# A change to a kernel

A Trainium2 kernel in Tile. Each change is traced through the code before it is run; then its result is given, and at the end why.

## The inputs

From the reference program:

~~~python
kernel_name = 'mk_sandwich_d2_jaxref_r8_d8c273'
~~~

The reference program's inputs, by name, type and shape:

~~~text
L0_attn_x: float32 [4, 1024, 128]
L0_attn_time_decay: float32 [128]
L0_attn_time_first: float32 [128]
L0_attn_time_shift: float32 [1, 1, 128]
L0_attn_Wk: float32 [128, 128]
L0_attn_Wv: float32 [128, 128]
L0_attn_Wr: float32 [128, 128]
L0_attn_Wck: float32 [512, 128]
L0_attn_Wcv: float32 [128, 512]
L0_attn_Wcr: float32 [128, 128]
L0_attn_ln1_w: float32 [128]
L0_attn_ln1_b: float32 [128]
L0_attn_ln2_w: float32 [128]
L0_attn_ln2_b: float32 [128]
L0_ffn_w_gate: float32 [16, 128]
L0_ffn_w1_e: float32 [16, 64, 128]
L0_ffn_w3_e: float32 [16, 64, 128]
L0_ffn_w2_e: float32 [16, 128, 64]
L0_ffn_w1_s: float32 [128, 128]
L0_ffn_w3_s: float32 [128, 128]
L0_ffn_w2_s: float32 [128, 128]
L1_attn_Wq: float32 [128, 128]
L1_attn_Wk: float32 [128, 128]
L1_attn_Wv: float32 [128, 128]
L1_attn_Wbeta: float32 [128, 32]
L1_attn_bbeta: float32 [32]
L1_attn_Wo: float32 [128, 128]
L1_attn_bo: float32 [128]
L1_attn_ln_gamma: float32 [128]
L1_attn_ln_beta: float32 [128]
L1_ffn_attn_norm_w: float32 [128]
L1_ffn_ffn_norm_w: float32 [128]
L1_ffn_wq: float32 [128, 128]
L1_ffn_wk: float32 [32, 128]
L1_ffn_wv: float32 [32, 128]
L1_ffn_wo: float32 [128, 128]
L1_ffn_gate_w: float32 [8, 128]
L1_ffn_expert_w: float32 [8, 128, 128]
~~~

## The kernel

This version passes the check below. Parts that the changes do not touch are left out, as marked.

~~~python
from collections import deque
from contextlib import ExitStack
import numpy as np
import concourse.bass as bass
import concourse.tile as tile
from concourse import mybir
from concourse.masks import make_causal_mask, make_identity
from concourse._compat import with_exitstack
FP = mybir.dt.float32
BF = mybir.dt.bfloat16
AF = mybir.ActivationFunctionType
ALU = mybir.AluOpType
AX = mybir.AxisListType
PSUM = bass.MemoryType.PSUM
P = 128
NB = 4
T = 1024
CH = 512
NH = T // CH
NBLK = T // P
MASKED = -1.0e30
VECS = [
    "time_first", "time_shift", "ln1_w", "ln1_b", "ln2_w", "ln2_b", "bo", "ln_gamma",
    "ln_beta", "attn_norm_w", "ffn_norm_w", "bbeta0", "bbeta1",
]
VI = {n: i for i, n in enumerate(VECS)}
def r3(ap, a):
    return ap.rearrange("p (a b) -> p a b", a=a)
@with_exitstack
def sandwich(ctx: ExitStack, tc: tile.TileContext, x, vecs, cmats, rope, wa, wb, wc, wd, out):
    nc = tc.nc
    const = ctx.enter_context(tc.tile_pool(name="const", bufs=1))
    dram = ctx.enter_context(tc.tile_pool(name="dram", bufs=2, space=bass.MemoryType.DRAM))
    for_a = ExitStack()
    pa = for_a.enter_context(tc.tile_pool(name="pa", bufs=1, side="left"))
    pb = ctx.enter_context(tc.tile_pool(name="pb", bufs=1, side="right"))
    nc.scalar.preload_act_table_set("natural_log_exp_and_others")
    cm = const.tile([P, 3 * P + 64], FP, name="cm")
    nc.sync.dma_start(out=cm, in_=cmats)
    center, mean, selden = (cm[:, i * P : (i + 1) * P] for i in range(3))
    into = r3(cm[:, 3 * P :], 2)
    vt = const.tile([P, len(VECS)], FP, name="vt")
    nc.sync.dma_start(out=vt, in_=vecs)
    def vec(name):
        i = VI[name]
        return vt[:, i : i + 1]
    xT = [const.tile([P, T], FP, name=f"xT{b}") for b in range(NB)]
    means = const.tile([P, NB, NBLK], FP, name="means")
    xtok = {}
    def load_x(b, h):
        xt = pa.tile([P, 4, P], FP, tag="xtok", name="xtok", bufs=2)
        nc.sync.dma_start(out=xt, in_=x[b, h * CH : (h + 1) * CH, :].rearrange("(n p) c -> p n c", p=P))
        xtok[b, h] = xt
    load_x(0, 0)
    wat = pa.tile([P, 12, P], FP, name="wat", bufs=1)
    nc.sync.dma_start(out=wat, in_=wa.rearrange("p (a b) -> p a b", a=12))
    load_x(0, 1)
    wbt = pb.tile([P, 3 * 1024 + 3 * 128 + 16], FP, name="wbt")
    nc.sync.dma_start(out=wbt, in_=wb)
    wct = const.tile([P, 4 * P + 32], FP, name="wct", bufs=1)
    nc.sync.dma_start(out=wct, in_=wc)
    ident = const.tile([P, P], FP, name="ident")
    make_identity(nc, ident)
    def filled(val, name):
        t = const.tile([P, 1], FP, name=name)
        nc.gpsimd.memset(t, val)
        return t
    one = filled(1.0, "one")
    eps5 = filled(1e-5, "eps5")
    eps6 = filled(1e-6, "eps6")
    eps10 = filled(1e-10, "eps10")
    eps11 = filled(1e-11, "eps11")
    class Room:
        def __init__(self, pool, stage, bufs, sbuf=None, own=""):
            self.pool, self.stage, self.bufs, self.sbuf, self.own = pool, stage, bufs, sbuf, own
        def __call__(self, shape, name, dt=FP):
            return self.pool.tile(shape, dt, tag="mm" + self.stage, name=name, bufs=self.bufs)
        def scratch(self, tag, shape=(P, CH), bufs=2):
            return self.sbuf.tile(list(shape), FP, tag=tag + self.own, name=tag, bufs=bufs)
    def chunk(h):
        return slice(h * CH, (h + 1) * CH)
    def rstd(var, eps, scale=1.0, to=None):
        r = var if to is None else to
        nc.scalar.activation(r, var, AF.Ln, bias=eps, scale=scale)
        nc.scalar.activation(r, r, AF.Exp, scale=-0.5)
        return r
    def mean_square(pp, src, bias=0.0):
        sq = pp.scratch("rs")
        nc.scalar.activation(sq, src, AF.Square, bias=bias)
        return project(pp, mean, sq, "ln_v")
    def mean_square_steps(pp, src):
        sq = pp.scratch("rs")
        nc.scalar.activation(sq, src, AF.Square)
        yield
        ps = project(pp, mean, sq, "ln_v")
        yield
        return ps
    def sigmoid(dst, src, plus=0.0):
        nc.vector.tensor_scalar(dst, src, plus, -41.0, ALU.add, ALU.max)
        nc.scalar.activation(dst, dst, AF.Exp, scale=-1.0)
        nc.scalar.activation(dst, dst, AF.Ln, bias=one)
        nc.scalar.activation(dst, dst, AF.Exp, scale=-1.0)
    def project(pp, lhsT, rhs, name):
        ps = pp([P, CH], name)
        nc.tensor.matmul(ps, lhsT=lhsT, rhs=rhs, start=True, stop=True)
        return ps
    def topk(vals, nb, n_e, k, restart, pool):
        v8 = pool.tile([P, nb, 8], FP, name="v8")
        for n in range(nb):
            nc.vector.max(out=v8[:, n, :], in_=vals[:, n, :])
        yield
        shape = [P, nb, n_e]
        thr = v8[:, :, k - 1 : k].to_broadcast(shape)
        sel = pool.tile(shape, FP, name="sel")
        nc.vector.tensor_tensor(sel, vals, thr, op=ALU.is_gt)
        eq = pool.tile(shape, FP, name="eq")
        nc.vector.tensor_tensor(eq, vals, thr, op=ALU.is_equal)
        left = pool.tile([P, nb, 1], FP, name="left")
        yield
        nc.vector.tensor_reduce(left, sel, AX.X, ALU.add)
        nc.vector.tensor_scalar(left, left, -1.0, float(k), ALU.mult, ALU.add)
        nth = pool.tile(shape, FP, name="nth")
        flat = "p n e -> p (n e)"
        nc.vector.tensor_tensor_scan(
            nth.rearrange(flat), restart.rearrange(flat), eq.rearrange(flat), 0.0,
            op0=ALU.mult, op1=ALU.add,
        )
        yield
        nc.vector.tensor_tensor(nth, nth, left.to_broadcast(shape), op=ALU.is_le)
        nc.vector.tensor_mul(eq, eq, nth)
        nc.vector.tensor_add(sel, sel, eq)
        return sel
    def restarts(nb, n_e, pool, name):
        t = pool.tile([P, nb, n_e], FP, name=name, bufs=1)
        nc.gpsimd.memset(t, 1.0)
        nc.gpsimd.memset(t[:, :, 0:1], 0.0)
        return t
    def normalized(w, nb, n_e, plus, pool):
        s = pool.tile([P, nb, 1], FP, name="wsum")
        nc.vector.tensor_reduce(s, w, AX.X, ALU.add)
        if plus:
            nc.vector.tensor_scalar_add(s, s, plus)
        nc.vector.reciprocal(s, s)
        nc.vector.tensor_mul(w, w, s.to_broadcast([P, nb, n_e]))
    nfirst = const.tile([P, 1], FP, name="nfirst")
    nc.gpsimd.tensor_scalar_mul(nfirst, vec("time_first"), -1.0)
    def stage_a(b, pp):
        own = pp.own
        ts = vec("time_shift")
        def buf(tag, shape=(P, CH), bufs=1):
            return pa.tile(list(shape), FP, tag=tag + own, name=tag, bufs=bufs)
        x1 = buf("x1", (P, T))
        h2 = buf("h2", (P, T + 1))
        carry = buf("carry", (P, 4), 2)
        nc.gpsimd.tensor_copy(carry[:, 0:1], ts)
        nc.gpsimd.memset(carry[:, 1:2], 0.0)
        nc.gpsimd.memset(carry[:, 2:3], 1.0)
        nc.gpsimd.memset(carry[:, 3:4], 0.0)
        def chained(tag, which):
            t = buf(tag, (P, CH + 1))
            nc.gpsimd.tensor_copy(t[:, 0:1], carry[:, which : which + 1])
            return t
        def keep(t, which, h):
            if h + 1 < NH:
                nc.gpsimd.tensor_copy(carry[:, which : which + 1], t[:, CH : CH + 1])
        def sigmoid_steps(dst, src, plus=0.0):
            nc.vector.tensor_scalar(dst, src, plus, -41.0, ALU.add, ALU.max)
            yield
            nc.scalar.activation(dst, dst, AF.Exp, scale=-1.0)
            nc.scalar.activation(dst, dst, AF.Ln, bias=one)
            nc.scalar.activation(dst, dst, AF.Exp, scale=-1.0)
            yield
        for h in range(NH):
            c = chunk(h)
            if (b, h) not in xtok:
                load_x(b, h)
            xt = xtok[b, h]
            at = means[:, b, h * 4 : h * 4 + 4]
            nc.vector.tensor_reduce(at, xt, AX.X, ALU.add)
            nc.vector.tensor_scalar_mul(at, at, 1.0 / P)
            nc.gpsimd.tensor_sub(xt, xt, at.unsqueeze(2).to_broadcast([P, 4, P]))
# ... lines 182 to 201 left out
            nc.gpsimd.tensor_sub(xxx, hs[:, 1:], hs[:, :CH])
            nc.vector.scalar_tensor_tensor(xxx, xxx, ts, hs[:, 1:], op0=ALU.mult, op1=ALU.add)
            yield
            k, v, r = buf("k"), buf("v"), buf("r")
# ... lines 206 to 220 left out
            yield
            nc.vector.tensor_tensor_scan(ss[:, 1:], d, ss[:, 1:], ss[:, 0:1], op0=ALU.mult, op1=ALU.add)
            keep(ss, 2, h)
            yield from later_r
# ... lines 225 to 236 left out
            aa = chained("aa", 3)
            nc.vector.tensor_tensor_scan(aa[:, 1:], e1, e2, aa[:, 0:1], op0=ALU.mult, op1=ALU.add)
            keep(aa, 3, h)
            yield
# ... lines 241 to 260 left out
        for h in range(NH):
# ... lines 262 to 264 left out
            nc.gpsimd.tensor_sub(xx2, h2[:, c], now)
            nc.vector.scalar_tensor_tensor(xx2, xx2, ts, now, op0=ALU.mult, op1=ALU.add)
            yield
            rc = buf("r")
# ... lines 269 to 271 left out
            for j in range(4):
                kc = pa.tile([P, CH], FP, tag="kc", name="kc", bufs=4)
# ... lines 274 to 292 left out
    tri = pb.tile([P, 4, 4], FP, name="tri")
# ... lines 294 to 302 left out
    def centered(w3d, n, pool, name):
        m = pool.tile([P, n, 1], FP, name=name, bufs=1)
        nc.vector.tensor_reduce(m, w3d, AX.X, ALU.add)
        nc.vector.tensor_scalar_mul(m, m, 1.0 / P)
        nc.gpsimd.tensor_sub(w3d, w3d, m.to_broadcast([P, n, P]))
# ... lines 308 to 310 left out
    def gates_b(b, pp):
        n1 = []
        ready_b[b] = n1, dram.tile([16, 8, T], FP, tag="rows", name="rows")
        for h in range(NH):
# ... lines 315 to 317 left out
            n1.append(pb.tile([P, CH], FP, tag="n1", name="n1", bufs=2))
# ... lines 319 to 327 left out
        s = pb.tile([P, NBLK, 16], FP, name="s")
# ... lines 329 to 336 left out
        hi = pb.tile([P, NBLK * 4, 2], FP, name="hi")
        lo = pb.tile([P, NBLK * 4, 2], FP, name="lo")
# ... lines 339 to 342 left out
        best = pb.tile([P, NBLK * 4], FP, name="best")
        nc.vector.tensor_max(best, hi[:, :, 0], hi[:, :, 1])
        second = pb.tile([P, NBLK * 4], FP, name="second")
        nc.vector.tensor_tensor(second, hi[:, :, 0], hi[:, :, 1], op=ALU.min)
        other = pb.tile([P, NBLK * 4], FP, name="other")
# ... lines 348 to 354 left out
        gt = pb.tile(shape, FP, name="gt")
        nc.vector.tensor_tensor(gt, theirs, mine, op=ALU.is_gt)
        ge = pb.tile(shape, FP, name="ge")
# ... lines 358 to 361 left out
        allowed = pb.tile([P, NBLK, 4], FP, name="allowed")
        nc.vector.tensor_reduce(allowed, gt, AX.X, ALU.add)
        nc.vector.tensor_single_scalar(allowed, allowed, 2.0, op=ALU.is_lt)
        masked = pb.tile([P, NBLK, 16], FP, name="masked")
# ... lines 366 to 373 left out
        for h in range(NH):
# ... lines 375 to 378 left out
            comb = pb.tile([16, CH], FP, tag="gate", name="comb", bufs=3)
# ... lines 380 to 385 left out
    def gate_of(b, h, j):
        gate = pb.tile([P, CH], FP, tag="gate", name="gate", bufs=3)
        rows = ready_b[b][1].rearrange("(c e) k t -> c (e k) t", e=2)
        nc.sync.dma_start(out=gate, in_=rows[j][:, chunk(h)].unsqueeze(1).to_broadcast([16, 8, CH]))
        return gate
    def stage_b(b, h, pp, bank_y):
        n1, c = ready_b[b][0][h], chunk(h)
        order = [8, 0, 1, 2, 3, 4, 5, 6, 7]
        py = bank_y([P, CH], "y")
        pgs, pups, acts, sigs = {}, {}, {}, {}
        gates = {j: gate_of(b, h, j) for j in range(3)}
        for n in range(len(order) + 3):
# ... lines 398 to 400 left out
            if n - 1 in acts:
                g = sigs[n - 1] = pb.tile([P, CH], FP, tag="g", name="g", bufs=2)
# ... lines 403 to 409 left out
            if n < len(order):
                acts[n] = pb.tile([P, CH], FP, tag="hid", name="hid", bufs=4)
# ... lines 412 to 434 left out
    wrot = const.tile([P, 2, P], FP, name="wrot", bufs=1)
# ... lines 436 to 440 left out
    wbrep = const.tile([P, 2, P], FP, name="wbrep", bufs=1)
# ... lines 442 to 447 left out
    gcenter = const.tile([P, P], FP, name="gcenter", bufs=1)
    nc.vector.tensor_scalar_mul(gcenter, center, vec("ln_gamma"))
    less = const.tile([P, 2], FP, name="less", bufs=1)
    with tc.tile_pool(name="pp0", bufs=1, space=PSUM) as pp0:
        for i, name in enumerate(("bo", "ln_beta")):
            ps = pp0.tile([P, 1], FP, name="less_ps", bufs=1)
# ... lines 454 to 457 left out
    LAG = 8
    def wait_for_it():
        for _ in range(LAG):
            yield
    def stage_c(b, pp, banks=None, then=None):
        own = {"n": 0}
        def state(i):
            if banks is None:
                return pc.tile([P, CH], FP, tag=f"st{i}", name=f"st{i}")
            tags = ["qs", "st0", "qs", "st1", "qs", "beta0", "qs", "st0", "qs", "st1", "beta1", "phi0"]
            tag = tags[own["n"] % len(tags)]
            own["n"] += 1
            return pc.tile([P, CH], FP, tag=tag, name=f"st{i}", bufs={"qs": 5, "st0": 2, "st1": 2}.get(tag, 1))
        behind_c = pc.tile([P, 2, 9], FP, tag="behind_c", name="behind_c")
        for h in range(NH):
            c = chunk(h)
            n2 = pc.tile([P, CH], FP, tag="n2", name="n2", bufs=1)
            if banks is None:
                phi = [pc.tile([P, CH], FP, tag=f"phi{i}", name=f"phi{i}", bufs=1) for i in range(2)]
                beta = [pc.tile([P, CH], FP, tag=f"beta{i}", name=f"beta{i}", bufs=1) for i in range(2)]
            else:
                phi = [
                    banks.tile([P, CH], FP, tag="q", name="q_phi"),
                    pc.tile([P, CH], FP, tag="phi1", name="phi1", bufs=1),
                ]
                beta = [banks.tile([P, CH], FP, tag=f"beta{i}", name=f"beta{i}_ps") for i in range(2)]
            turn = [pc.tile([P, CH], FP, tag="vrep", name=f"turn{i}", bufs=3) for i in range(2)]
# ... lines 485 to 493 left out
            v = pc.tile([P, CH], FP, tag="o", name="v")
            nc.scalar.copy(v, pv)
            yield
            rows = dram.tile([P, CH], FP, tag="v", name="v_rows")
            nc.sync.dma_start(out=rows, in_=v)
            by_e = rows.rearrange("(h e) t -> e h t", e=8)
            for i in range(2):
                straight = project(pp, wqk[i], n2, "qk_ps")
                yield
                u = pc.tile([P, CH], FP, tag="kv", name="u")
                w = pc.tile([P, CH], FP, tag="kv", name="w")
                nc.vector.tensor_mul(u, straight, turn[0])
                turned = project(pp, wrot[:, i, :], n2, "rot_ps")
                yield
                nc.vector.tensor_mul(w, turned, turn[1])
                if banks is None:
                    pbt = project(pp, wbrep[:, i, :], n2, "beta_ps")
# ... lines 511 to 514 left out
                nc.gpsimd.tensor_add(u, u, w)
                nc.vector.tensor_scalar(beta[i], pbt, vec(f"bbeta{i}"), -41.0, ALU.add, ALU.max)
                yield
                nc.vector.tensor_scalar_min(w, u, 0.0)
# ... lines 519 to 523 left out
                yield
                nc.vector.scalar_tensor_tensor(phi[i], u, 0.0, w, op0=ALU.max, op1=ALU.add)
                nc.vector.tensor_scalar(beta[i], beta[i], 0.001, 0.999, ALU.max, ALU.min)
                yield
# ... lines 528 to 530 left out
            def fetch(e):
                values[e] = pc.tile([P, CH], FP, tag="vrep", name="vrep", bufs=3)
                nc.sync.dma_start(out=values[e], in_=by_e[e].unsqueeze(1).to_broadcast([16, 8, CH]))
            def keyed(e):
                kvs[e] = pc.tile([P, CH], FP, tag="kv", name="kv")
                nc.gpsimd.tensor_mul(kvs[e], values.pop(e), k)
            def scan(e, i):
                if i == 0:
                    sts[e] = [state(m) for m in range(2)]
                before = behind_c[:, i, e : e + 1]
                nc.vector.tensor_tensor_scan(
                    sts[e][i], beta[i], kvs[e], before if h else 0.0, op0=ALU.mult, op1=ALU.add,
                )
            def add(e):
                s0, s1 = sts.pop(e)
                if h + 1 < NH:
                    for i, st in enumerate((s0, s1)):
                        nc.scalar.copy(behind_c[:, i, e : e + 1], st[:, CH - 1 : CH])
                if banks is None:
                    sums_e[e] = [pc.tile([P, CH], FP, tag="qs", name="qs", bufs=5)]
                    nc.gpsimd.tensor_add(sums_e[e][0], s0, s1)
                else:
                    sums_e[e] = [s0, s1]
            def times_q(e):
                for s_ in sums_e[e]:
                    nc.vector.tensor_mul(s_, s_, q)
# ... lines 557 to 559 left out
            for n, e in enumerate(order + [None, None, None]):
                if n + 1 < len(order):
                    keyed(order[n + 1])
                if e is not None:
                    scan(e, 0)
                    yield
# ... lines 566 to 569 left out
                if 1 <= n <= len(order):
                    add(order[n - 1])
                yield
                if 2 <= n <= len(order) + 1:
                    times_q(order[n - 2])
                yield
                if n == 3:
# ... lines 577 to 581 left out
                    qz = pc.tile([P, CH], FP, tag="qz", name="qz", bufs=1)
                    nc.scalar.activation(qz, den, AF.Ln, bias=eps6)
                    nc.scalar.activation(qz, qz, AF.Exp, scale=-1.0)
                if n in ((7, 11) if banks is None else (6, 10)):
# ... lines 586 to 595 left out
                    o = pc.tile([P, CH], FP, tag="o", name="o")
# ... lines 597 to 603 left out
            hh = pc.tile([P, CH], FP, tag="kv", name="hh")
            nc.vector.scalar_tensor_tensor(hh, po, bo_c, n2, op0=ALU.add, op1=ALU.add)
            yield
            var = yield from mean_square_steps(pp, hh)
# ... lines 608 to 613 left out
            ho = pc.tile([P, CH], FP, tag="kv", name="ho")
# ... lines 615 to 620 left out
            yield
            yield
            nc.gpsimd.tensor_add(xT[b][:, c], xT[b][:, c], ho)
            yield
            if then is not None:
                yield from then(b, h)
    def whole(steps):
        for _ in steps:
            pass
    pp_c = ctx.enter_context(tc.tile_pool(name="pp1c", bufs=1, space=PSUM))
    banks_b, banks_a, banks_q = ExitStack(), ExitStack(), ExitStack()
    pp_b = banks_b.enter_context(tc.tile_pool(name="pp1b", bufs=1, space=PSUM))
    pp_a = banks_a.enter_context(tc.tile_pool(name="pp1a", bufs=1, space=PSUM))
    SIDE, BEHIND = 3, 12
    rooms_a = [Room(pp_a, "a", 3, pa, f"_{i}") for i in range(SIDE)]
    room_b = Room(pp_b, "b", 3, pb)
    running, waiting = [], list(range(NB))
    count = 0
    while running or waiting:
        if waiting and (len(running) == 0 or (len(running) < SIDE and count >= BEHIND)):
            b = waiting.pop(0)
            running.append(stage_a(b, rooms_a[b % SIDE]))
            count = 0
        running = [g for g in running if not next(g, True)]
        count += 1
    banks_a.close()
    for_a.close()
    pc = ctx.enter_context(tc.tile_pool(name="pc", bufs=2, side="left", reuse_waits="tile"))
    room_c = Room(pp_c, "c", 2, pc)
    pp_q = banks_q.enter_context(tc.tile_pool(name="pp1q", bufs=1, space=PSUM, reuse_waits="tile"))
    whole(gates_b(0, room_b))
    for h in range(NH):
        whole(stage_b(0, h, room_b, room_b))
    whole(stage_c(0, room_c, pp_q))
    pk = ctx.enter_context(tc.tile_pool(name="pk", bufs=1, side="left", reuse_waits="tile"))
    pe = ctx.enter_context(tc.tile_pool(name="pe", bufs=2, side="left", reuse_waits="tile"))
    room_f, room_m = room_c, Room(pp_c, "c", 2, pb)
    wdt = pk.tile([P, 128 + 32 + 32 + 128 + 8], FP, name="wdt")
    nc.sync.dma_start(out=wdt, in_=wd[:, 0:328])
    identb = pk.tile([P, P], BF, name="identb")
    nc.gpsimd.tensor_copy(identb, ident)
    later = pk.tile([P, 4, P], BF, name="later")
    m = pe.tile([P, P], FP, tag="a", name="m", bufs=1)
    make_causal_mask(nc, m, MASKED)
    for k in range(4):
        nc.gpsimd.tensor_copy(later[:, k, :], m)
    wv_d, wo_d, wgate_d = wdt[:, 160:192], wdt[:, 192:320], wdt[:, 320:328]
    restart8 = restarts(4, 8, pk, "restart8")
    QSCALE = float(1.0 / np.sqrt(8).astype(np.float32))
    KROWS, ROWS = 72, 75
    keys_r = [pk.tile([P, 4, CH], BF, name=f"keys_r{i}") for i in range(3)]
    for kr in keys_r:
        nc.gpsimd.memset(kr[64:128], -1.0)
    def parts3(dst, src):
        nc.gpsimd.tensor_sub(src, src, dst[:, 0])
        nc.gpsimd.tensor_copy(dst[:, 1], src)
        nc.gpsimd.tensor_sub(dst[:, 2], src, dst[:, 1])
    def keys_of(b, h):
        return keys_r[(b * NH + h) % 3]
    QT = 2 * P
    n3s, qrs, vas, drams, sums, pavs = {}, {}, {}, {}, {}, {}
    held = deque()
    behind_it = deque()
    moving = deque()
    now, due = [0], []
    def later_on(ticks, fn):
        due.append((now[0] + ticks, fn))
    def heads(b, h):
        c = chunk(h)
        if h == 0:
            vas[b] = pe.tile([P, NBLK, 4, 32], FP, tag="va", name="va")
            nc.gpsimd.memset(vas[b], 0.0)
            nc.gpsimd.memset(vas[b][:, :, :, 8:9], 1.0)
            drams[b] = (
                dram.tile([T // QT, 3, P, QT], BF, tag="dq", name="dq"),
                dram.tile([NH, 3, 32, CH], BF, tag="dk", name="dk"),
            )
        dq, dk = drams[b]
        n3 = n3s[b, h] = pe.tile([P, CH], FP, tag="n3", name="n3", bufs=4)
        a = pe.tile([P, CH], FP, tag="a", name="a", bufs=1)
        var = yield from mean_square_steps(room_f, xT[b][:, c])
        rs = rstd(var, eps5, to=room_f.scratch("rs"))
        both = rstd(var, eps11, scale=1.0 + 1e-6)
        yield
        nc.gpsimd.tensor_mul(n3, xT[b][:, c], rs)
        nc.vector.scalar_tensor_tensor(a, xT[b][:, c], vec("attn_norm_w"), both, op0=ALU.mult, op1=ALU.mult)
        yield
        for w, n, scale, to, name in (
            (wdt[:, 128:160], 32, 1.0, [dk[h]], "k"), (wdt[:, 0:128], P, QSCALE, [dq[2 * h], dq[2 * h + 1]], "q"),
        ):
            ps = room_f([n, CH], name + "_ps")
            nc.tensor.matmul(ps, lhsT=w, rhs=a, start=True, stop=True)
            yield
            whole_ = pe.tile([n, CH], FP, tag="whole", name=name + "w", bufs=1)
            part = pe.tile([n, 3, CH], BF, tag="part", name=name + "p", bufs=1)
            nc.scalar.activation(part[:, 0], ps, AF.Copy, scale=scale)
            nc.scalar.activation(whole_, ps, AF.Copy, scale=scale)
            yield
            parts3(part, whole_)
            yield
            yield
            for n_, to_ in enumerate(to):
                of_ = slice(n_ * CH // len(to), (n_ + 1) * CH // len(to))
                nc.sync.dma_start(out=to_.rearrange("i p t -> p i t"), in_=part[:, :, of_])
            yield
        pv = room_f([P, 4, 32], "v_ps")
        for j in range(4):
            nc.tensor.matmul(pv[:, j, :], lhsT=a[:, j * P : (j + 1) * P], rhs=wv_d, start=True, stop=True)
        yield
        for j in range(4):
            nc.vector.tensor_copy(vas[b][:, h * 4 + j, :, 0:8], r3(pv[:, j, :], 4))
        yield
    def spread_keys(b, h):
        for i in range(3):
            for j in range(3):
                nc.sync.dma_start(
                    out=keys_of(b, h)[3 * i + j : KROWS : 9].rearrange("r g t -> r (g t)"),
                    in_=drams[b][1][h, j].rearrange("(d g) t -> d (g t)", d=8),
                )
            yield
    def spread_queries(b, n):
        qr = qrs[b, n] = pe.tile([P, 16, QT], BF, tag="qr", name="qr", bufs=3)
        for i in range(3):
            for j in range(3):
                nc.sync.dma_start(
                    out=qr[3 * i + j : KROWS : 9].rearrange("r h t -> r (h t)"),
                    in_=drams[b][0][n, i].rearrange("(d h) t -> d (h t)", d=8),
                )
                if j < 2:
                    yield
            yield
    def maxima(b, i):
        qr = qrs[b, i // 2]
        tb = slice(i % 2 * P, (i % 2 + 1) * P)
        half = i // 4
        n_s = (i % 4 + 1) * P
        in_bank = CH // n_s
        ms = pe.tile([P, 2, 16], FP, tag="ms", name="ms", bufs=3)
        def late(h0):
            sc = to_max([P, CH], "sm")
            view = r3(sc[:, : in_bank * n_s], in_bank)
            for k in range(in_bank):
                h = h0 + k
                nc.tensor.matmul(
                    view[:, k, :], lhsT=qr[0:KROWS, h, tb], rhs=keys_of(b, half)[0:KROWS, h // 4, 0:n_s],
                    start=(k == 0), stop=False, skip_group_check=True,
                )
            nc.tensor.matmul(
                view[:, :, n_s - P :], lhsT=identb, rhs=later[:, :in_bank, :], start=False, stop=True,
                skip_group_check=True,
            )
            nc.vector.tensor_reduce(ms[:, 0, h0 : h0 + in_bank], view, AX.X, ALU.max)
        def early(h):
            sc = to_max([P, CH], "sm")
            nc.tensor.matmul(
                sc, lhsT=qr[0:KROWS, h, tb], rhs=keys_of(b, 0)[0:KROWS, h // 4, :], start=True, stop=True
            )
            nc.vector.tensor_reduce(ms[:, 1, h : h + 1], sc, AX.X, ALU.max)
        def rows():
            mp = pe.tile([P, 3, 16], BF, tag="mp", name="mp", bufs=3)
            left = pe.tile([P, 16], FP, tag="ml", name="ml", bufs=3)
            top = ms[:, 0]
            if half:
                nc.vector.tensor_max(top, top, ms[:, 1])
            nc.vector.tensor_copy(mp[:, 0], top)
            nc.vector.tensor_sub(left, top, mp[:, 0])
            nc.vector.tensor_copy(mp[:, 1], left)
            nc.vector.tensor_sub(mp[:, 2], left, mp[:, 1])
            def turned():
                pm = to_max([48, P], "m_ps", BF)
                nc.tensor.transpose(pm, mp.rearrange("p i h -> p (i h)"), identb)
                def kept():
                    mt = pe.tile([48, P], BF, tag="mt", name="mt", bufs=3)
                    nc.vector.tensor_copy(mt, pm)
                    def placed():
                        for k in range(3):
                            nc.sync.dma_start(
                                out=qr[KROWS + k : KROWS + k + 1, :, tb], in_=mt[16 * k : 16 * k + 16, :]
                            )
                    later_on(3, placed)
                later_on(1, kept)
            later_on(5, turned)
        units = [lambda h0=h0: late(h0) for h0 in range(0, 16, in_bank)]
        if half:
            units += [lambda h=h: early(h) for h in range(16)]
        return units + [rows]
    def weighted(b, i):
        qr, va = qrs[b, i // 2], vas[b]
        tb = slice(i % 2 * P, (i % 2 + 1) * P)
        ta = slice(i % 4 * P, (i % 4 + 1) * P)
        def products():
            for _ in range(4):
                j, g, pr = held.popleft()[1:]
                if (j, g) == (0, 0):
                    pavs[b, i] = pp([P, CH], "av")
                nc.tensor.matmul(
                    pavs[b, i][32 * g : 32 * g + 32, :], lhsT=va[:, j, g, :], rhs=pr, start=(j == 0), stop=(j == i),
                )
            if j == i:
                later_on(1, finish)
        def unit(j, g):
            sc = scores([P, CH], "sc")
            nc.tensor.matmul(
                sc, lhsT=keys_of(b, j // 4)[0:ROWS, g, j % 4 * P : (j % 4 + 1) * P], rhs=qr[0:ROWS, 4 * g : 4 * g + 4, tb],
                start=True, stop=True,
            )
            pr = pd.tile([P, CH], FP, tag="pr", name="pr", bufs=9)
            nc.scalar.activation(pr, sc, AF.Exp)
            if j == i:
                every = r3(pr, 4)
                nc.gpsimd.affine_select(
                    out=every, in_=every, compare_op=ALU.is_ge, fill=0.0, base=0,
                    pattern=[[0, 4], [1, P]], channel_multiplier=-1,
                )
            held.append((products, j, g, pr))
            if len(held) > 6:
                held[0][0]()
        def finish():
            av = pd.tile([P, CH], FP, tag="avs", name="av_sb", bufs=1)
            nc.scalar.copy(av, pavs.pop((b, i)))
            if i % 4 == 0:
                sums[b, i // 4] = dram.tile([4, 4, 9, CH], FP, tag="sums", name="sums", bufs=4)
            to = sums[b, i // 4].rearrange("g r d t -> g d r t")
            def stored():
                for g in range(4):
                    nc.sync.dma_start(out=to[g][:, :, ta], in_=r3(av[32 * g : 32 * g + 9, :], 4))
                if i % 4 == 3:
                    behind_it.append(experts(b, i // 4))
            later_on(4, stored)
        return [lambda j=j, g=g: unit(j, g) for j in range(i + 1) for g in range(4)]
    def project_out(b, h):
        n3, of = n3s[b, h], sums.pop((b, h))
        num = pb.tile([P, CH], FP, tag="hid", name="num", bufs=4)
        den = pb.tile([P, CH], FP, tag="gate", name="den", bufs=3)
        heads_of = of.rearrange("g r d t -> (g r) d t")
        nc.sync.dma_start(out=den, in_=heads_of[:, 8:9].to_broadcast([16, 8, CH]))
        nc.sync.dma_start(out=num, in_=heads_of[:, 0:8])
        yield from wait_for_it()
        nc.scalar.activation(den, den, AF.Ln)
        nc.scalar.activation(den, den, AF.Exp, scale=-1.0)
        yield
        yield
        nc.gpsimd.tensor_mul(num, num, den)
        yield
        yield
        yield
        po = room_m([P, CH], "wo_ps")
        nc.tensor.matmul(po, lhsT=wo_d, rhs=num, start=True, stop=True)
        nc.vector.tensor_add(n3, po, n3)
        yield
    def experts(b, h):
        yield from wait_for_it()
        yield from project_out(b, h)
        c = chunk(h)
        hT = n3s[b, h]
        n4 = pd.tile([P, CH], FP, tag="n4", name="n4", bufs=1)
        var = yield from mean_square_steps(room_m, hT)
        rs = rstd(var, eps6)
        yield
        nc.vector.scalar_tensor_tensor(n4, hT, vec("ffn_norm_w"), rs, op0=ALU.mult, op1=ALU.mult)
        yield
        pg = room_m([P, 4, 8], "gate_ps")
        for n in range(4):
            nc.tensor.matmul(pg[:, n, :], lhsT=n4[:, n * P : (n + 1) * P], rhs=wgate_d, start=True, stop=True)
        yield
        lg = pd.tile([P, 4, 8], FP, name="lg")
        nc.vector.tensor_copy(lg, pg)
        yield
        sel = yield from topk(lg, 4, 8, 2, restart8, pd)
        top = pd.tile([P, 4, 1], FP, name="top")
        nc.vector.tensor_reduce(top, lg, AX.X, ALU.max)
        nc.vector.tensor_sub(lg, lg, top.to_broadcast([P, 4, 8]))
        yield
        nc.scalar.activation(lg, lg, AF.Exp)
        yield
        yield
        nc.vector.tensor_mul(sel, sel, lg)
        normalized(sel, 4, 8, 0.0, pd)
        yield
        yield
        yield
        pt = room_m([8, CH], "comb_ps")
        for n in range(4):
            nc.tensor.transpose(pt[:, n * P : (n + 1) * P], sel[:, n, :], ident)
        yield
        comb = pb.tile([8, CH], FP, tag="gate", name="comb", bufs=3)
        nc.scalar.copy(comb, pt)
        yield
        yield
        row = dram.tile([8, CH], FP, tag="row", name="row")
        nc.sync.dma_start(out=row, in_=comb)
        yield
        gates = []
        def spread_gate():
            every = pb.tile([P, CH], FP, tag="gate", name="every", bufs=3)
            nc.sync.dma_start(out=every, in_=row[len(gates)].partition_broadcast(P))
            gates.append(every)
        for e in range(3):
            spread_gate()
        yield from wait_for_it()
        y = room_y([P, CH], "y")
        nc.tensor.matmul(y, lhsT=center, rhs=hT, start=True, stop=False)
        shares = []
        def weigh():
            shares.append(pb.tile([P, CH], FP, tag="hid", name="share", bufs=4))
            nc.gpsimd.tensor_mul(shares[-1], n4, gates[len(shares) - 1])
        for _ in range(2):
            weigh()
            spread_gate()
            yield
        for e in range(8):
            if e < 6:
                weigh()
            if len(gates) < 8:
                spread_gate()
            yield
            nc.tensor.matmul(y, lhsT=wexp[:, e, :], rhs=shares[e], start=False, stop=(e == 7))
            yield
        nc.scalar.copy(n4, y)
        yield
        var = yield from mean_square_steps(room_m, n4)
        rs = rstd(var, eps5)
        yield
        nc.vector.tensor_mul(n4, n4, rs)
        yield
        nc.gpsimd.tensor_add(n4, n4, xT[b][:, c])
        yield
        yield
        px = room_m([P, 4, P], "x_t")
        for j in range(4):
            nc.tensor.transpose(px[:, j, :], n4[:, j * P : (j + 1) * P], ident)
        yield
        last = pb.tile([P, 4, P], FP, tag="g", name="last", bufs=2)
        nc.vector.tensor_add(last, px, means[:, b, h * 4 : h * 4 + 4].unsqueeze(2).to_broadcast([P, 4, P]))
        for _ in range(4):
            yield
        nc.sync.dma_start(
            out=out[b, h * CH : (h + 1) * CH, :].rearrange("(n p) c -> p n c", p=P), in_=last,
        )
        yield
    AHEAD = 2
    blocks = [(b, i) for b in range(NB) for i in range(NBLK)]
    def units_of(n):
        first = weighted(*blocks[n])
        second = []
        if n + AHEAD < len(blocks):
            b, i = blocks[n + AHEAD]
            while moving:
                whole(moving.popleft())
            assert (b, i // 2) in qrs
            second = maxima(b, i)
        done = 0
        for k, u in enumerate(first):
            yield u
            while done < len(second) and (done + 1) * len(first) <= (k + 1) * len(second):
                yield second[done]
                done += 1
        yield from second[done:]
    ready = set()
    def headed(b, h):
        yield from heads(b, h)
        ready.add((b, h))
    def front():
        for b in range(1, NB):
            yield from stage_c(b, room_f, then=headed)
    def experts16(b):
        if b not in ready_b:
            yield from gates_b(b, room_m)
        for h in range(NH):
            if (b, h) not in ready_16:
                yield from stage_b(b, h, room_m, room_y)
    coming = front()
    PER_TICK, PER_TICK_BEHIND = 0.65, 0.85
    owed = [0.0, 0.0]
    def advance():
        if next(coming, True):
            owed[0] = -1.0e9
    def tick():
        now[0] += 1
        while due and min(due, key=lambda d: d[0])[0] <= now[0]:
            first = min(due, key=lambda d: d[0])
            due.remove(first)
            first[1]()
        if moving and next(moving[0], True):
            moving.popleft()
        owed[0] += PER_TICK
        if owed[0] >= 1.0:
            owed[0] -= 1.0
            advance()
        owed[1] = min(owed[1] + PER_TICK_BEHIND, 1.9)
        if behind_it and owed[1] >= 1.0:
            owed[1] -= 1.0
            if next(behind_it[0], True):
                behind_it.popleft()
    for h in range(NH):
        whole(heads(0, h))
        whole(spread_keys(0, h))
        for n in range(2 - h):
            whole(spread_queries(0, n + 2 * h))
    ready_16 = {(1, 0)}
    whole(gates_b(1, room_b))
    whole(stage_b(1, 0, room_b, room_b))
    banks_q.close()
    banks_b.close()
    pd = ctx.enter_context(tc.tile_pool(name="pd", bufs=2, side="right", reuse_waits="tile"))
    pm, ps, pav, py_ = (
        ctx.enter_context(tc.tile_pool(name="pp2" + n, bufs=1, space=PSUM, reuse_waits="tile")) for n in "msdy"
    )
    to_max, scores, pp, room_y = Room(pm, "m", 2), Room(ps, "s", 2), Room(pav, "d", 1), Room(py_, "y", 1)
    wexp = pd.tile([P, 8, P], FP, name="wexp", bufs=1)
    nc.sync.dma_start(out=wexp, in_=wd[:, 328:].rearrange("p (e o) -> p e o", e=8))
    centered(wexp, 8, pd, "wmean")
    with tc.manual_schedule():
        for b in (1, 2):
            behind_it.append(experts16(b))
        for n in range(AHEAD):
            for u in maxima(*blocks[n]):
                u()
                tick()
        for n, (b, i) in enumerate(blocks):
            if i == 0:
                while (b, 1) not in ready and b:
                    advance()
                if b:
                    later_on(6, lambda b=b: moving.append(spread_keys(b, 1)))
                    later_on(6, lambda b=b: moving.append(spread_queries(b, 2)))
            if i == 2:
                later_on(4, lambda b=b: moving.append(spread_queries(b, 3)))
            if i == 5 and b + 1 < NB:
                while (b + 1, 0) not in ready:
                    advance()
                moving.append(spread_keys(b + 1, 0))
                moving.append(spread_queries(b + 1, 0))
            if i == 6 and b + 3 < NB:
                behind_it.append(experts16(b + 3))
            if i == 6 and b + 1 < NB:
                later_on(4, lambda b=b: moving.append(spread_queries(b + 1, 1)))
            for u in units_of(n):
                u()
                tick()
        while held:
            held[0][0]()
            tick()
        while due or behind_it:
            tick()
def _constants():
    cmats = np.zeros((P, 3 * P + 64), np.float32)
    cmats[:, :P] = np.eye(P, dtype=np.float32) - np.float32(1 / P)
    cmats[:, P : 2 * P] = np.float32(1 / P)
    head = np.arange(P) // 8
    row = np.arange(P)
    cmats[:, 2 * P : 3 * P] = head[:, None] == (row % 16)[None, :]
    for i in range(2):
        cmats[:, 3 * P + 48 * i : 3 * P + 48 * i + 16] = head[:, None] == np.arange(16)[None, :]
    inv = np.float32(1.0) / np.power(np.float32(10000.0), np.arange(0, 8, 2, dtype=np.float32) / np.float32(8))
    freq = np.arange(T, dtype=np.float32)[:, None] * inv.astype(np.float32)[None, :]
    cos, sin = np.cos(freq).T, np.sin(freq).T
    rope = np.zeros((P, 2, T), np.float32)
    for p in range(P):
        rope[p, 0] = cos[p % 4]
        rope[p, 1] = sin[p % 4] if p % 8 >= 4 else -sin[p % 4]
    return cmats, rope.reshape(P, -1)
def _arrays(i):
    cmats, rope = _constants()
    a = {n: np.asarray(v) for n, v in i.items()}
    L0, F0, L1, F1 = "L0_attn_", "L0_ffn_", "L1_attn_", "L1_ffn_"
    bbeta = a[L1 + "bbeta"].reshape(16, 2)
    by_name = {
        "time_first": a[L0 + "time_first"], "time_shift": a[L0 + "time_shift"].reshape(P),
        "ln1_w": a[L0 + "ln1_w"], "ln1_b": a[L0 + "ln1_b"], "ln2_w": a[L0 + "ln2_w"], "ln2_b": a[L0 + "ln2_b"],
        "bo": a[L1 + "bo"], "ln_gamma": a[L1 + "ln_gamma"], "ln_beta": a[L1 + "ln_beta"],
        "attn_norm_w": a[F1 + "attn_norm_w"], "ffn_norm_w": a[F1 + "ffn_norm_w"],
        "bbeta0": np.repeat(bbeta[:, 0], 8), "bbeta1": np.repeat(bbeta[:, 1], 8),
    }
    def rows(w):
        return w.reshape(-1, P, w.shape[1]).transpose(1, 0, 2).reshape(P, -1)
    wa = [a[L0 + "Wk"].T, a[L0 + "Wv"].T, a[L0 + "Wr"].T, a[L0 + "Wck"].T, rows(a[L0 + "Wcv"].T), a[L0 + "Wcr"].T]
    wb = [
        a[F0 + "w1_e"].reshape(1024, P).T, a[F0 + "w3_e"].reshape(1024, P).T,
        rows(a[F0 + "w2_e"].transpose(0, 2, 1).reshape(1024, P)),
        a[F0 + "w1_s"].T, a[F0 + "w3_s"].T, a[F0 + "w2_s"].T, a[F0 + "w_gate"].T,
    ]
    wo_rows = a[L1 + "Wo"].reshape(16, 2, 4, P).transpose(2, 1, 0, 3).reshape(P, P)
    wc = [a[L1 + "Wq"], a[L1 + "Wk"], a[L1 + "Wv"], wo_rows, a[L1 + "Wbeta"]]
    def by_d(w):
        return w.reshape(P, -1, 8).transpose(0, 2, 1).reshape(P, -1)
    wd = [
        by_d(a[F1 + "wq"].T), by_d(a[F1 + "wk"].T), a[F1 + "wv"].T, a[F1 + "wo"].T, a[F1 + "gate_w"].T,
        a[F1 + "expert_w"].reshape(1024, P).T,
    ]
    return {
        "x": a[L0 + "x"], "vecs": np.stack([by_name[n] for n in VECS], axis=1), "cmats": cmats, "rope": rope,
        **{n: np.concatenate(w, axis=1) for n, w in (("wa", wa), ("wb", wb), ("wc", wc), ("wd", wd))},
    }
def kernel(**inputs):
    import concourse.bacc as _bacc
    from concourse.bass_utils import run_bass_kernel_spmd as _run
    nc = _bacc.Bacc("TRN2", target_bir_lowering=False, num_devices=1)
    arrays, args = {}, []
    for name, a in _arrays(inputs).items():
        a = np.ascontiguousarray(a)
        arrays[f"in_{name}_dram"] = a
        args.append(nc.dram_tensor(f"in_{name}_dram", a.shape, mybir.dt.from_np(a.dtype), kind="ExternalInput").ap())
    out = nc.dram_tensor("out_0_dram", (NB, T, P), FP, kind="ExternalOutput").ap()
    with tile.TileContext(nc) as tc:
        sandwich(tc, *args, out)
    r = _run(nc, [arrays], core_ids=[0])
    return r.results[0]["out_0_dram"]
~~~

## The check

Each version is built for the chip and then run in the instruction-level simulator with its race detector on. The run must end, and the outputs must be finite and agree with the reference within bounds. A version can fail by a data race, a semaphore race, a deadlock, NaN or inf, wrong values, a read of memory that it has not written, or a refusal by the build. The simulator fills memory that was never written with NaN and refuses most reads of bytes that still belong to an earlier tile. Tile gives a tile its slot at its first write; tiles of one tag take their slots in the order in which the code first writes them, while other ready work may be reordered; a deadlock over slots is found when the kernel is built.

## Change 1, to the kernel above

~~~diff
--- before.py
+++ after.py
@@ -91,6 +91,7 @@
     def mean_square_steps(pp, src):
         sq = pp.scratch("rs")
         nc.scalar.activation(sq, src, AF.Square)
+        yield
         yield
         ps = project(pp, mean, sq, "ln_v")
         yield
@@ -705,6 +706,7 @@
         nc.gpsimd.tensor_mul(n3, xT[b][:, c], rs)
         nc.vector.scalar_tensor_tensor(a, xT[b][:, c], vec("attn_norm_w"), both, op0=ALU.mult, op1=ALU.mult)
         yield
+        yield
         for w, n, scale, to, name in (
             (wdt[:, 128:160], 32, 1.0, [dk[h]], "k"), (wdt[:, 0:128], P, QSCALE, [dq[2 * h], dq[2 * h + 1]], "q"),
         ):
@@ -799,7 +801,7 @@
                             )
                     later_on(3, placed)
                 later_on(1, kept)
-            later_on(5, turned)
+            later_on(9, turned)
         units = [lambda h0=h0: late(h0) for h0 in range(0, 16, in_bank)]
         if half:
             units += [lambda h=h: early(h) for h in range(16)]
~~~

### Trace

1. The diff, hunk by hunk.
 - Hunk 1: one more `yield` in `mean_square_steps`, between the `AF.Square` into `sq` (tag "rs", SBUF) and `project` (tag "mm"+stage, PSUM).
 - Hunk 2: one more `yield` in `heads`, after `a` is written and before the k/q projections.
 - Hunk 3: `later_on(5, turned)` becomes `later_on(9, turned)`. This moves the transpose of `mp`, the copy to `mt` and the DMAs into `qr[KROWS + k ...]`, rows 72 to 74.

2. Hunk 1. Is a PSUM bank held longer? `ps = project(...)` follows the added yield, so only `sq` waits. `sq` is read by that matmul, and Tile orders the Square before it. The next "rs" tile in `heads` is `to=room_f.scratch("rs")`, first written after `var` returns. With two slots, `sq` and `rs` both fit, and `front` runs one generator at a time. The uses inside `gates_b` and `stage_b` are on left-out lines. In the printed callers the added yield only spends a step.

3. Hunk 2. Which tiles live across it? `both = rstd(var, eps11, ...)` works in place in the PSUM tile `var`, and its last reader, `scalar_tensor_tensor(a, ..., both, ...)`, stands before the new yield. Tile `a` has `bufs=1`, but the next `a` comes only in a later `heads`. Could `heads` finish too late for `spread_keys`? `while (b, 1) not in ready and b: advance()` and `while (b + 1, 0) not in ready: advance()` force it to finish. This hunk closes.

4. Hunk 3, who writes rows 72 to 74. `spread_queries` writes `qr[3 * i + j : KROWS : 9]`, with 3i+j from 0 to 8, so rows 0 to 71 only. Rows 72, 73, 74 come solely from `placed`. The reader is `unit`: `rhs=qr[0:ROWS, 4 * g : 4 * g + 4, tb]` with ROWS = 75. The question is whether `placed` is called before that reader in every block, since Tile can order a read only behind a write already traced.

5. The chain is `rows` called at time t, `turned` in the tick reaching t+9, `kept` at t+10, `placed` at t+13. In the old code that was t+5, t+6, t+9.

6. Middle trips. `rows` for block n+2 is the last unit of block n, so all of block n+1 lies between. Its shortest form is i=0: 4 units plus `maxima` for i=2 (n_s=384, in_bank=1, 16 late units and `rows`), 21 ticks. Block i=6 has 28 plus 5, block i=7 has 32 plus 9. In the last batch i=6 has 28 and no second list. All exceed 13, so these trips close. `mp`, `ml` and `mt` with three slots also suffice.

7. First trips, where the preamble runs both `maxima` lists with no full block between. `now` starts at 0.
 - Block 0: n_s=128, in_bank=4, units at h0=0,4,8,12 called at now=0..3, `rows` at now=4, then now=5. `turned` is due at 13.
 - Block 1: n_s=256, in_bank=2, eight units at now=5..12, `rows` at now=13. The tick to 13 runs `turned` of block 0. The tick to 14 runs `kept`, which sets `placed` due at 17.
 - The block loop begins at now=14. For b=0, i=0 nothing is forced, and `units_of(0)` yields `unit(0, 0)` first.

8. So `unit(0, 0)` is called at now=14, three ticks before `placed`. Old values: `turned` 9, `kept` 10, `placed` 13, one tick before the read. Could `later_on` be drained earlier? `tick` calls only entries with due time <= now, and `units_of` drains `moving`, not `due`. `tc.manual_schedule()` gives no line that would move the later DMA ahead; traced as a write after the read, it waits behind the read.

9. Extent of the bad read. After `unit(0, 0)`, `units_of` yields four second units (5*4 > 17) at now=15..18, and `placed` runs at 17. `unit(0, 1)` comes at now=19 and is good. Only the first matmul reads `qr[72:75, 0:4, 0:128]` unwritten. That `qr` is the first tile of its tag, so no earlier `qr` filled these bytes. Pool `pe` stands on the left side, where `pa` lay before `for_a.close()`, so the bytes are either older `pa` data or never written. The key rows there are -1.0 from `memset(kr[64:128], -1.0)`, so the contents do enter the scores.

10. Weighing: the scheduling count is fixed, so the early read happens on every schedule. It is a read of tile bytes nobody has written, met at the first `unit`. The forecast is an unwritten or stale read, ahead of NaN.

Verdict before the run: it reads memory that it has not written, or goes out of bounds (chance of passing: 3 in 100).

### Result

The version read memory that it had not written, or went out of bounds.

~~~text
RuntimeError: Attempt to read data for sbuf tensor qr_2165 (id: 418) accessed memory that's potentially conflicting with
  - k_705 (line 152, id: 128)
  - xxx_1015 (line 152, id: 180)
~~~

## Trying a fix

Steps 7 to 9 found it: `qr_2165` is the first `qr`, and `k_705` and `xxx_1015` are the older `pa` bytes under its unplaced rows. Only `blocks[0]` lacks a full block before its reader, so only its `turned` needs the shorter delay that brings `placed` to tick 13.

~~~diff
--- before.py
+++ after.py
@@ -802,5 +802,5 @@
                     later_on(3, placed)
                 later_on(1, kept)
-            later_on(9, turned)
+            later_on(5 if (b, i) == blocks[0] else 9, turned)
         units = [lambda h0=h0: late(h0) for h0 in range(0, 16, in_bank)]
         if half:
~~~

For block 0, `turned`, `kept` and `placed` run at 9, 10 and 13, before `unit(0, 0)` at 14. Block 1 has `rows` at 13 and `placed` at 26, before its first unit at 35; later blocks keep the delay of 9. No tick is added, so `front` and `behind_it` advance as in the version that built. What remains is a fault of the added yields, hidden behind the early read. Chance of passing: 90 in 100.

The patched version passed the check.

The patched version passed, so block 0's shorter delay removed the early read; it was not run on a chip. The patch cures the fault, since `placed` is traced at tick 13, before `unit(0, 0)` at 14. It gives up the longer delay for block 0 alone. Three further ticks before the block loop would have kept that too. No run tested the two added `yield` hunks alone.

## Why change 1 failed

The deciding rule is the check's: most reads of bytes that still belong to an earlier tile are refused, and this matmul's read of `qr` is one. Tile orders a read only behind writes already traced. Before the change the delay of 5 let `placed` be traced one tick ahead of block 0's first matmul in `unit`.

A chip would be harmed (not run). The matmul multiplies those stale bytes by the -1.0 key rows and feeds `AF.Exp`. A moderate shift would cancel in the division by `den`, but fp32 bytes taken as bf16 can overflow or underflow.

The trace in hindsight. The forecast was right, for the real cause. Steps 7 and 8 decided it, and recounted, their values hold, as do the 21 ticks of step 6 and the `unit(0, 1)` call at now = 19 in step 9. Step 9 left open whether the bytes were older `pa` data or never written; the message settles it as older data. Step 2 set aside lines that are left out, and nothing in the failure rested on them.

To carry over. When a delay counted in ticks is lengthened, count the ticks from the writer's call to the reader's at the start-up trip as well as the steady ones. Here only the first block, whose `rows` is followed by block 1's 9 preamble units instead of a full block, lost its margin.
